# A change to a kernel

A Trainium2 kernel in raw Bass. Each change is traced through the code before it is run; then its result is given, and at the end why.

## The inputs

From the reference program:

~~~python
kernel_name = 'mk_xattn_ffn_d2_seqx_r8_5e05f7'
~~~

The reference program's inputs, by name, type and shape:

~~~text
x: float32 [128, 64, 128]
ctx_1024: float32 [128, 64, 128]
mask_BxS2_bf0: bool [128, 64]
L0_xattn_Wq: float32 [128, 128]
L0_xattn_bq: float32 [128]
L0_xattn_Wk: float32 [128, 128]
L0_xattn_bk: float32 [128]
L0_xattn_Wv: float32 [128, 128]
L0_xattn_bv: float32 [128]
L0_xattn_Wo: float32 [128, 128]
L0_xattn_bo: float32 [128]
L0_ffn_norm_scale: float32 [128]
L0_ffn_gate_w: float32 [32, 128]
L0_ffn_gate_b: float32 [32]
L0_ffn_w1: float32 [32, 256, 128]
L0_ffn_b1: float32 [32, 256]
L0_ffn_w2: float32 [32, 128, 128]
L0_ffn_b2: float32 [32, 128]
L1_xattn_Wq: float32 [128, 128]
L1_xattn_bq: float32 [128]
L1_xattn_Wk: float32 [128, 128]
L1_xattn_bk: float32 [128]
L1_xattn_Wv: float32 [128, 128]
L1_xattn_bv: float32 [128]
L1_xattn_Wo: float32 [128, 128]
L1_xattn_bo: float32 [128]
L1_ffn_gate_w: float32 [8, 128]
L1_ffn_w1: float32 [8, 352, 128]
L1_ffn_w3: float32 [8, 352, 128]
L1_ffn_w2: float32 [8, 128, 352]
~~~

## The kernel

This version passes the check below. Parts that the changes do not touch are left out, as marked.

~~~python
from contextlib import ExitStack
from functools import partial
import concourse.bass as bass
from concourse import mybir
F32 = mybir.dt.float32
BF16 = mybir.dt.bfloat16
F16 = mybir.dt.float16
I32 = mybir.dt.int32
U32 = mybir.dt.uint32
U8 = mybir.dt.uint8
ALU = mybir.AluOpType
ACT = mybir.ActivationFunctionType
AX = mybir.AxisListType
P = 128
B, S, D = 128, 64, 128
HEADS = 16
HD = D // HEADS
TOKENS = B * S
TILES = TOKENS // P
ITERS = TILES // 2
UNITS = 4
# ... lines 22 to 24 left out
E0, K0, F0 = 32, 4, 128
# ... lines 26 to 31 stand in the diff
ADDS_FROM = EARLY_GROUPS + 1
# ... lines 33 to 40 left out
    def __init__(self, m, c, base=0):
        self.m, self.c, self.base = m, c, base
        self.n = m * 2 + c
        self.half = m + c // 2
# ... lines 45 to 51 left out
    def __init__(self, m4, c, base=0):
# ... lines 53 to 60 left out
    eng.nop(nofuse=True)
def build(nc, a, out, ts, ys, bias_parts):
    with ExitStack() as ctx:
        def sb(name, shape, dt=F32):
            return ctx.enter_context(nc.sbuf_tensor(name, shape, dt))
        def sem(name):
            return ctx.enter_context(nc.semaphore(name))
        bank = [ctx.enter_context(nc.psum_tensor(f"bank{i}", [P, 512], F32)) for i in range(8)]
        X = sb("X", [P, TILES, D])
        token_of_slot = sb("token_of_slot", [P, SLOT_TILES[0]], I32)
        W = sb("W", [P, E0 * 3 * F0])
        top = sb("top", [P, TILES, 8])
        top_at = sb("top_at", [P, TILES, 8], U32)
        wts = sb("wts", [P, TILES, K1])
        pay = sb("pay", [P, TILES, 2 * K0])
# ... lines 76 to 101 stand in the diff
        def carve(width, dt=F32):
            lo = place[0]
            place[0] += width if dt in (F32, I32, U32) else (width + 1) // 2
            assert place[0] <= ARENA, place[0]
            v = arena[:, lo:place[0]]
            return v if dt == F32 else v.bitcast(dt)
# ... lines 108 to 112 left out
        W0a = W[:, 0:E0 * 256].rearrange("p (e f) -> p e f", e=E0)
        W0b = W[:, E0 * 256:E0 * 384].rearrange("p (e f) -> p e f", e=E0)
# ... lines 115 to 192 stand in the diff
                nc.vector.tensor_scalar(mask_rows[:].rearrange("b i s -> b (i s)"), mask_u8, MASKED, None,
# ... lines 194 to 200 stand in the diff
                dve.wait_ge(bo_split, 2)
                nc.vector.tensor_tensor(bo_r, bo_f, bo_p[0], ALU.subtract).then_inc(bo_split, 1)
                dve.wait_ge(bo_split, 3)
                nc.vector.tensor_copy(bo_p[1], bo_r).then_inc(bo_split, 1)
                dve.wait_ge(bo_split, 4)
                nc.vector.tensor_tensor(bo_p[2], bo_r, bo_p[1], ALU.subtract).then_inc(bo_split, 1)
                dve.wait_ge(bo_split, 5)
                for q in range(2):
                    nc.vector.tensor_scalar(bo3[q][:], bo_p[0][:, q * D:(q + 1) * D], ident[:, 0:1], None, ALU.mult
                                            ).then_inc(bo_split, 1)
                for c in (1, 2):
                    dve.wait_ge(bo_split, 5 + 2 * c)
# ... lines 213 to 232 stand in the diff
        ys_rows = ys.rearrange("(g c p) d -> g p c d", c=GROUP, p=P)
        x_in = [sem(f"x_in{q}") for q in range(2)]
        ctx_in = [sem(f"ctx_in{q}") for q in range(2)]
        t_stored = [sem(f"t_stored{q}") for q in range(2)]
        gathered = [sem(f"gathered{q}") for q in range(2)]
        weights_out = sem("weights_out")
# ... lines 239 to 244 left out
        def attention(layer):
# ... lines 246 to 270 left out
            gw = gate_w[:, E0:E0 + E1] if layer else gate_w[:, 0:E0]
            U_, O_, R_, M_, P_ = bank[0:4], bank[4], bank[5], bank[6], bank[7]
# ... lines 273 to 282 stand in the diff
                for n in range(ITERS - 4, ITERS + 4):
                    at(n)
            with nc.Block() as block:
                @block.sync
                def _(sp):
                    def load(i):
# ... lines 289 to 291 left out
                        if not layer:
                            sp.dma_start(tiles(X, i), x_rows[:, bass.ds(i.n * 2, 2), :]).then_inc(x_in[q], 16)
                        sp.dma_start(ctx_t[q].rearrange("p (i d) -> p i d", i=2),
                                     ctx_rows[:, bass.ds(i.n * 2, 2), :]).then_inc(ctx_in[q], 16)
                    def store(i):
                        sp.wait_ge(s["t_ready"], i.g + 1)
                        sp.dma_start(ts_rows[:, bass.ds(i.n * 2, 2), 0:D],
# ... lines 299 to 304 stand in the diff
                    with sp.Fori(STORE_LAG // 2, ITERS // 2) as m:
# ... lines 306 to 309 left out
                        store(Step(0, n, base))
# ... lines 311 to 317 stand in the diff
                        if k == 0 and i.n >= 2:
# ... lines 319 to 373 left out
                    def body(i, on):
# ... lines 375 to 378 left out
                            scale_inputs(ex)
# ... lines 380 to 385 stand in the diff
                            pool.wait_ge(s["keys"], nx.n + 1)
# ... lines 387 to 406 left out
                    if layer:
# ... lines 408 to 413 stand in the diff
                    def stats(i, st, mv, stats_sem, moments_sem):
# ... lines 415 to 528 left out
                    def body_with_sums(i, on):
# ... lines 530 to 550 left out
                        if on(-3):
# ... lines 552 to 558 stand in the diff
                        act.wait_ge(s["t_psum"], i.g * UNITS + r + 1)
# ... lines 560 to 576 left out
                    def place_values(i):
                        act.wait_ge(s["v_psum"], i.g + 1)
                        for u in range(2):
                            rows = slice(64 * u, 64 * u + 64)
# ... lines 581 to 619 left out
                    def body(i, on):
# ... lines 621 to 636 left out
                        if on(0) and layer:
                            act.wait_ge(s["mx_psum"], i.g + 1)
                            nc.scalar.activation(mxT, R_[:, 0:2 * P], ACT.Copy).then_inc(s["mx_here"], 1)
# ... lines 640 to 642 left out
                        if on(1) and layer:
# ... lines 644 to 654 stand in the diff
                            pe.wait_ge(s["probs"], i.g * UNITS)
# ... lines 656 to 658 left out
                        if not layer:
                            for r, b in tiles_rb:
                                rows = slice(32 * r, 32 * r + 32)
# ... lines 662 to 667 left out
                        for w in range(2):
                            for r, b in tiles_rb:
                                rows = slice(32 * r, 32 * r + 32)
# ... lines 671 to 746 left out
                    def next_values(i):
                        pe.wait_ge(s["qk"] if layer else s["queries"], i.n + 1)
                        for b in range(4):
                            for u in range(2):
                                last = nc.tensor.matmul(P_[64 * u:64 * u + 64, b * P:(b + 1) * P],
                                                        CX[i.par][:, b * S:(b + 1) * S], wv, start=True, stop=True)
# ... lines 753 to 758 stand in the diff
                        for w in range(2):
# ... lines 760 to 811 left out
                    def body_with_rotation(i, on):
# ... lines 813 to 843 left out
                        if on(2):
# ... lines 845 to 850 stand in the diff
        hot = sem("hot")
        ranks = sem("ranks")
        expo = sem("expo")
# ... lines 854 to 870 stand in the diff
            count = carve(E)
            count_i = carve(E, I32)
            padded = carve(E)
            pad_end = carve(E)
            shift = carve(E)
            diag = carve(E)
            my_end = carve(1)
            slot_f = carve(TILES * K)
            start_of_tile = carve(NT)
            ge = carve(NT, BF16)
            e_f = tile_e[:, 0:NT]
            word_f = carve(NT // GROUP)
# ... lines 883 to 897 stand in the diff
                    def link(ins):
# ... lines 899 to 927 stand in the diff
                    nc.vector.tensor_copy(count[:, 0:1], ends[:, 0:1])
                    link(nc.vector.tensor_tensor(count[:, 1:E], ends[:, 1:E], ends[:, 0:E - 1], ALU.subtract))
# ... lines 930 to 937 left out
                    link(nc.vector.tensor_tensor(diag[0:E, :], pad_end[0:E, :], ident[0:E, 0:E], ALU.mult))
# ... lines 939 to 957 stand in the diff
# ... lines 958 to 968 left out
                @block.scalar
# ... lines 970 to 989 stand in the diff
                                     ).then_inc(owner, 1)
                if not layer:
                    @block.sync
                    def _(sp):
                        sp.wait_ge(chain, weighed_at[0])
                        sp.dma_start(ts_rows[:, :, D:ROW], pay[:]).then_inc(weights_out, 16)
        hots_high, hots_low = sem("hots_high"), sem("hots_low")
        scaled = sem("scaled")
        summed = sem("summed")
        split = sem("split")
        def invert(layer):
            K = K1 if layer else K0
            NT = SLOT_TILES[layer]
            PAIRS = TILES // 2
# ... lines 1004 to 1013 stand in the diff
            ik = lambda v: v.rearrange("p (i k) -> p i k", k=K)
            with nc.Block() as block:
                if not layer:
                    assert place[0] <= ARENA - b12_words
                    @block.sync
                    def _(sp):
                        sp.wait_ge(b_moved, 5)
# ... lines 1021 to 1033 stand in the diff
                    nc.vector.tensor_scalar(ik(low_i), slot[:, :, 0:K], P - 1, None, ALU.bitwise_and
                                            ).then_inc(split, 1)
                    dve.wait_ge(split, 2 * layer + 1)
# ... lines 1037 to 1043 stand in the diff
                            dve.wait_ge(summed, n + base - 2)
                        for part, w, hot, done in ((low, P, hot_low, hots_low), (high, NT, hot_high, hots_high)):
                            nc.vector.tensor_tensor(
# ... lines 1047 to 1050 left out
                                ALU.is_equal).then_inc(done, 1)
                    def link(ins):
                        chained[0] += 1
                        ins.then_inc(chain, 1)
                        dve.wait_ge(chain, chained[0])
# ... lines 1056 to 1066 left out
                def _(act):
# ... lines 1068 to 1074 stand in the diff
                        if n >= 3:
# ... lines 1076 to 1084 left out
                def _(pe):
                    for n in range(PAIRS):
                        c = n % 3
                        g, in_g = n // (QUARTER // 2), n % (QUARTER // 2)
                        pe.wait_ge(hots_high, n + base + 1)
                        pe.wait_ge(scaled, n + base + 1)
                        for j in range(2):
                            for k in range(K):
                                last = nc.tensor.matmul(
                                    total[g][:, 0:NT],
                                    by_id[c].rearrange("p (i k s) -> p i k s", i=2, k=K)[:, j, k, :],
                                    hot_high[c].rearrange("p (i s k) -> p i s k", i=2, k=K)[:, j, :, k],
                                    start=in_g == 0 and j == 0 and k == 0,
                                    stop=in_g == QUARTER // 2 - 1 and j == 1 and k == K - 1)
                        last.then_inc(summed, 1)
# ... lines 1100 to 1197 left out
        def experts0():
            groups = SLOT_TILES[0] // GROUP
            place[0] = 0
            XE = [carve(GROUP * ROW) for _ in range(4)]
# ... lines 1202 to 1209 left out
                def _(pool):
                    for n in range(groups):
                        if n >= 4:
                            hold(pool, e["xt_psum"], n - 3)
                            hold(pool, e["weighed"], n - 3)
                        gather(pool, n, XE, slots_in)
                @block.sync
                def _(sp):
                    group_loop(sp, 0, groups, lambda m, c: store_results(sp, Step(m, c), YE))
                    for q in range(2):
                        sp.wait_ge(results_out[q], 16 * groups // 2)
# ... lines 1221 to 1273 left out
                def _(act):
                    def body(i, ahead, main, behind):
                        nx, pv = i.at(1), i.at(-1)
                        if ahead:
                            act.wait_ge(e["xt_psum"], nx.g + 1)
                            nc.scalar.activation(XT[nx.par], A_[nx.par][:, :], ACT.Copy).then_inc(e["xt"], 1)
                        if behind:
                            act.wait_ge(e["ht_psum"], pv.g + 1)
                            nc.scalar.activation(AT[pv.par], C_[:, :], ACT.Copy).then_inc(e["ht"], 1)
                        if main:
                            act.wait_ge(e["clipped"], i.g * 2 + 2)
                            nc.scalar.activation(AG[i.par], GL[i.par], ACT.Gelu_apprx_sigmoid).then_inc(e["gated"], 1)
                    pipeline(act, groups, 0, body)
# ... lines 1287 to 1329 left out
        def experts1():
# ... lines 1331 to 1333 left out
            XE = [carve(GROUP * ROW) for _ in range(WIDE_RING)]
# ... lines 1335 to 1344 left out
                def _(pool):
                    for n in range(groups):
                        if n >= WIDE_RING:
                            hold(pool, e["xt_psum"], n + base - WIDE_RING + 1)
                        gather(pool, n, XE, wide_in)
                    for r in range(2):
                        pool.wait_ge(results_out[r], 16 * (EARLY_GROUPS + base) // 2)
                    pool.nop(nofuse=True)
                    for n in range(EARLY // 2):
                        final_gather(pool, n, gb)
                    for r in range(2):
                        pool.wait_ge(results_out[r], 16 * (groups + base) // 2)
                    pool.nop(nofuse=True)
                    for n in range(EARLY // 2, ITERS):
                        final_gather(pool, n, gb)
                @block.sync
                def _(sp):
                    group_loop(sp, 0, ADDS_FROM - 1, lambda m, c: store_results(sp, Step(m, c, base), YE))
                    store_results(sp, Step(0, ADDS_FROM - 1, base), YE)
                    for n in range(ADDS_FROM, groups):
                        for k in steps(n):
                            final_store(sp, k, res)
                        store_results(sp, Step(0, n, base), YE)
                    for q in range(2):
                        sp.wait_ge(results_out[q], 16 * (groups + base) // 2)
                    for n in range(overlapped, ITERS):
                        final_store(sp, n, res)
                    for q in range(2):
                        sp.wait_ge(stored[q], 16 * ITERS // 2)
# ... lines 1374 to 1500 left out
def kernel(**inputs):
    import numpy as np
    import concourse.bacc as bacc
# ... lines 1504 to 1521 stand in the diff
    arrays["w2_0"] = np.ascontiguousarray(i["L0_ffn_w2"].transpose(2, 0, 1))
    arrays["w13_1"] = np.ascontiguousarray(
        np.concatenate([i["L1_ffn_w1"].transpose(2, 0, 1), i["L1_ffn_w3"].transpose(2, 0, 1)], axis=2))
# ... lines 1525 to 1543 stand in the diff
    ts = nc.dram_tensor("expert_rows", (TOKENS, ROW), F32, kind="Internal").ap()
    ys = nc.dram_tensor("slot_results", (SLOT_TILES[0] * P, D), F32, kind="Internal").ap()
    parts = nc.dram_tensor("bias_parts", (3, E0, 3 * F0), BF16, kind="Internal").ap()
# ... lines 1547 to 1549 left out
~~~

## The check

Each version is built for the chip and then run in the instruction-level simulator with its race detector on. The run must end, and the outputs must be finite and agree with the reference within bounds. A version can fail by a data race, a semaphore race, a deadlock, NaN or inf, wrong values, a read of memory that it has not written, or a refusal by the build. The simulator fills memory that was never written with NaN and refuses most reads of bytes that still belong to an earlier tile.

## Change 1, to the kernel above

~~~diff
--- before.py
+++ after.py
@@ -26,6 +26,9 @@
 E1, K1, F1 = 8, 2, 352
 F1_BLOCKS = [128, 128, 96]
 GROUP = 4
+FIXED = {"ident": P, "cos": S, "sin": S, "gate_w": E0 + E1, "max_to": 4 * S, "den_of": 64, "bias_t": 9, "head_of": 4,
+         "gate_b": E0, "bias_r": 2 * D}
+FLAG = 65536
 SLOT_TILES = [TOKENS * K0 // P + E0, TOKENS * K1 // P + 2 * E1]
 EARLY = 44
 EARLY_GROUPS = (EARLY * K1 + E1) // GROUP
@@ -76,26 +79,25 @@
         tile_e = sb("tile_e", [P, SLOT_TILES[0]])
         slot = sb("slot", [P, TILES, K0], I32)
         group_experts = sb("group_experts", [1, SLOT_TILES[0] // GROUP], I32)
-        ident = sb("ident", [P, P])
-        head_of = sb("head_of", [P, 4])
+        fixed = sb("fixed", [P, sum(FIXED.values())])
+        def part_of(name):
+            at = sum(list(FIXED.values())[:list(FIXED).index(name)])
+            return fixed[:, at:at + FIXED[name]]
+        ident, cos, sin, gate_w, max_to, den_of, bias_t, head_of, gate_b = (
+            part_of(n) for n in ("ident", "cos", "sin", "gate_w", "max_to", "den_of", "bias_t", "head_of", "gate_b"))
+        bias_r = part_of("bias_r").rearrange("p (l d) -> p l d", l=2)
         before = sb("before", [P, P], BF16)
+        rank_of = sb("rank_of", [P, K0 * P], BF16)
+        flags = sb("flags", [P, K0])
         ones_b = sb("ones_b", [P, P], BF16)
         seq_of = sb("seq_of", [P, P], BF16)
         mask_rows = sb("mask_rows", [P, TILES, S], BF16)
-        cos = sb("cos", [P, S])
-        sin = sb("sin", [P, S])
         ones_f = sb("ones_f", [P, 1])
         power = sb("power", [P, 4])
-        max_to = sb("max_to", [P, 4 * S])
-        den_of = sb("den_of", [P, 2 * 32])
         sel_of = sb("sel_of", [P, 512], BF16)
         mx = sb("mx", [P, 2 * P])
         bo3 = [sb(f"bo3_{q}", [P, D], BF16) for q in range(2)]
         Wm = sb("Wm", [P, 10, D])
-        bias_t = sb("bias_t", [P, 9])
-        bias_r = sb("bias_r", [P, 2, D])
-        gate_w = sb("gate_w", [P, E0 + E1])
-        gate_b = sb("gate_b", [P, E0])
         Vp = [sb(f"Vp{q}", [P, 16 * 96]) for q in range(2)]
         arena = sb("arena", [P, ARENA])
         place = [0]
@@ -115,78 +117,52 @@
         W1a = W[:, 0:E1 * 704].rearrange("p (e f) -> p e f", e=E1)
         W1b = W[:, E1 * 704:E1 * 1088].rearrange("p (e f) -> p e f", e=E1)
         expert_in = sem("expert_in")
-        const_in = sem("const_in")
+        const_in, wm_in = sem("const_in"), sem("wm_in")
         b_in, b_moved = sem("b_in"), sem("b_moved")
-        setup_dve = sem("setup_dve")
-        setup_pool = sem("setup_pool")
-        N_CONST = 35
-        wide_t = carve(P)
-        mask_u8 = arena[:, 256:256 + TILES * S // 4].bitcast(U8)
-        seq_f = arena[:, 4096:4096 + P]
-        sel_f = arena[:, 4352:4352 + 512]
-        bo_f, bo_r = arena[:, 7168:7168 + 2 * D], arena[:, 7680:7680 + 2 * D]
-        bo_p = [arena[:, at:at + D].bitcast(BF16) for at in (8192, 8448, 8704)]
+        setup_dve, setup_pool = sem("setup_dve"), sem("setup_pool")
         mask_zero = sem("mask_zero")
         bv_wo = sem("bv_wo")
         bo_split = sem("bo_split")
-        part_f, rest = (arena[0:E0, at:at + 3 * F0] for at in (5120, 5632))
-        parts = [arena[0:E0, at:at + 3 * F0 // 2].bitcast(BF16) for at in (6144, 6400, 6656)]
-        with nc.Block() as block:
-            @block.scalar
-            def _(act):
+        N_CONST = 2 + 2 * UNITS
+        def setup():
+            casts = carve(P + P + 512)
+            before_f, seq_f, sel_f = casts[:, 0:P], casts[:, P:2 * P], casts[:, 2 * P:2 * P + 512]
+            mask_u8 = carve(TILES * S // 4).bitcast(U8)
+            bo_f, bo_r = carve(2 * D), carve(2 * D)
+            bo_p = [carve(2 * D, BF16) for _ in range(3)]
+            part_f, rest = carve(3 * F0)[0:E0], carve(3 * F0)[0:E0]
+            parts = [carve(3 * F0, BF16)[0:E0] for _ in range(3)]
+            def load_constants(sp):
+                sp.dma_start(casts, a["casts"]).then_inc(const_in, 16)
+                sp.dma_start(fixed[:], a["fixed"]).then_inc(const_in, 16)
+                sp.wait_ge(mask_zero, 1)
+                for r in range(UNITS):
+                    sp.dma_start(mask_u8[32 * r:32 * r + 2].rearrange("b (i s) -> b i s", i=TILES),
+                                 a["mask"].rearrange("(i b) s -> b i s", b=2)).then_inc(const_in, 16)
+                    sp.dma_start(mask_u8[32 * r + 4:32 * r + 8].rearrange("b (i w s) -> b i w s", w=2, s=S)[:, :, 0, :],
+                                 a["mask"].rearrange("(i q) s -> q i s", q=4)).then_inc(const_in, 16)
+            def load_experts(sp, j):
+                es = slice(j * E0 // 4, (j + 1) * E0 // 4)
+                sp.dma_start(W0a[:, es, :], a["w1_0"][:, es, :]).then_inc(expert_in, 16)
+                sp.dma_start(W0b[:, es, :], a["w2_0"][:, es, :]).then_inc(expert_in, 16)
+            def store_bias_parts(sp):
+                for n, moved in enumerate((1, 3, 4)):
+                    sp.wait_ge(b_moved, moved)
+                    sp.dma_start(bias_parts[n], parts[n]).then_inc(b_in, 16)
+            def load_weights(act):
+                act.dma_start(Wm[:].rearrange("p w d -> p (w d)").rearrange("p (w d) -> p w d", w=10), a["proj"]
+                              ).then_inc(wm_in, 16)
                 act.dma_start(part_f[:, 0:2 * F0], a["b1_0"]).then_inc(b_in, 16)
                 act.dma_start(part_f[:, 2 * F0:3 * F0], a["L0_ffn_b2"]).then_inc(b_in, 16)
-                for n, moved in enumerate((1, 3, 4)):
-                    act.wait_ge(b_moved, moved)
-                    act.dma_start(bias_parts[n], parts[n]).then_inc(b_in, 16)
-                act.wait_ge(b_in, 80)
-            @block.sync
-            def _(sp):
-                row = lambda x: x.rearrange("(a n) -> a n", a=1).broadcast_to([P, D])
-                col = lambda x: x.rearrange("(n a) -> n a", a=1)
-                loads = [(ident[:], a["ident"]), (head_of[:], a["head_of"]), (wide_t, a["before"]),
-                         (cos[:], a["cos"]), (sin[:], a["sin"]), (gate_w[:, 0:E0], a["gate0"]),
-                         (gate_w[:, E0:E0 + E1], a["gate1"]),
-                         (Wm[:].rearrange("p w d -> p (w d)").rearrange("p (w d) -> p w d", w=10), a["proj"]),
-                         (gate_b[:], a["L0_ffn_gate_b"].rearrange("(a n) -> a n", a=1).broadcast_to([P, E0])),
-                         (max_to[:], a["max_to"]), (den_of[:], a["den_of"]),
-                         (sel_f, a["sel_of"])]
-                for n, name in enumerate(("L0_xattn_bq", "L0_xattn_bk", "L1_xattn_bq", "L1_xattn_bk", "bqr", "bkr",
-                                          "L0_xattn_bv", "L1_xattn_bv", "L0_ffn_norm_scale")):
-                    loads.append((bias_t[:, n:n + 1], col(a[name])))
-                for n, name in enumerate(("L0_xattn_bo", "L1_xattn_bo")):
-                    loads.append((bias_r[:, n, :], row(a[name])))
-                for r in range(UNITS):
-                    rows = slice(32 * r, 32 * r + 2)
-                    loads.append((mask_u8[rows].rearrange("b (i s) -> b i s", i=TILES),
-                                  a["mask"].rearrange("(i b) s -> b i s", b=2)))
-                    loads.append((mask_u8[32 * r + 4:32 * r + 8].rearrange("b (i w s) -> b i w s", w=2, s=S)[:, :, 0, :],
-                                  a["mask"].rearrange("(i q) s -> q i s", q=4)))
-                    loads.append((seq_f[rows], a["seq_of"]))
-                assert len(loads) == N_CONST
-                sp.wait_ge(mask_zero, 2)
-                for dst, src in loads:
-                    sp.dma_start(dst, src).then_inc(const_in, 16)
-                sp.dma_start(W0a, a["w1_0"]).then_inc(expert_in, 16)
-                sp.dma_start(W0b, a["w2_0"]).then_inc(expert_in, 16)
-            @block.vector
-            def _(dve):
-                nc.vector.memset(arena[:, 256:256 + TILES * S // 4], 0.0).then_inc(mask_zero, 1)
-                nc.vector.memset(seq_f, 0.0).then_inc(mask_zero, 1)
+            def fill(dve):
+                nc.vector.memset(mask_u8.bitcast(F32), 0.0).then_inc(mask_zero, 1)
+                nc.vector.memset(power[:], -0.5)
                 nc.vector.memset(ones_b[:], 1.0)
                 nc.vector.memset(ones_f[:], 1.0)
                 nc.vector.memset(mx[:], 0.0)
-                nc.vector.memset(power[:], -0.5)
-                dve.wait_ge(b_in, 32)
-                nc.vector.tensor_copy(parts[0], part_f).then_inc(b_moved, 1)
-                dve.wait_ge(b_moved, 1)
-                nc.vector.tensor_tensor(rest, part_f, parts[0], ALU.subtract).then_inc(b_moved, 1)
-                dve.wait_ge(b_moved, 2)
-                nc.vector.tensor_copy(parts[1], rest).then_inc(b_moved, 1)
-                dve.wait_ge(b_moved, 3)
-                nc.vector.tensor_tensor(parts[2], rest, parts[1], ALU.subtract).then_inc(b_moved, 1)
+            def convert(dve):
                 dve.wait_ge(const_in, 16 * N_CONST)
-                nc.vector.tensor_copy(before[:], wide_t)
+                nc.vector.tensor_copy(before[:], before_f)
                 nc.vector.tensor_copy(seq_of[:], seq_f)
                 nc.vector.tensor_copy(sel_of[:], sel_f)
                 nc.vector.tensor_scalar(gate_w[:, 0:E0], gate_w[:, 0:E0], bias_t[:, 8:9], None, ALU.mult)
@@ -194,7 +170,7 @@
                                         ALU.mult).then_inc(setup_dve, 1)
                 dve.wait_ge(bv_wo, 1)
                 nc.vector.tensor_tensor(bo_f.rearrange("p (l d) -> p l d", l=2),
-                                        bank[0][:, 0:2 * D].rearrange("p (l d) -> p l d", l=2), bias_r[:],
+                                        bank[0][:, 0:2 * D].rearrange("p (l d) -> p l d", l=2), bias_r,
                                         ALU.add).then_inc(bo_split, 1)
                 dve.wait_ge(bo_split, 1)
                 nc.vector.tensor_copy(bo_p[0], bo_f).then_inc(bo_split, 1)
@@ -213,20 +189,30 @@
                     for q in range(2):
                         nc.vector.scalar_tensor_tensor(bo3[q][:], bo_p[c][:, q * D:(q + 1) * D], ident[:, c:c + 1],
                                                        bo3[q][:], ALU.mult, ALU.add).then_inc(bo_split, 1)
-                dve.wait_ge(setup_dve, 1)
-                dve.wait_ge(bo_split, 11)
-            @block.tensor
-            def _(pe):
+                dve.wait_ge(b_in, 32)
+                nc.vector.tensor_copy(parts[0], part_f).then_inc(b_moved, 1)
+                dve.wait_ge(b_moved, 1)
+                nc.vector.tensor_tensor(rest, part_f, parts[0], ALU.subtract).then_inc(b_moved, 1)
+                dve.wait_ge(b_moved, 2)
+                nc.vector.tensor_copy(parts[1], rest).then_inc(b_moved, 1)
+                dve.wait_ge(b_moved, 3)
+                nc.vector.tensor_tensor(parts[2], rest, parts[1], ALU.subtract).then_inc(b_moved, 1)
+                for k in range(K0):
+                    nc.vector.memset(flags[:, k:k + 1], float((K0 - k) * FLAG))
+                    nc.vector.scalar_tensor_tensor(rank_of[:, k * P:(k + 1) * P], ident[:], float((K0 - k) * FLAG),
+                                                   before_f, ALU.mult, ALU.add)
+            def output_bias(pe):
                 pe.wait_ge(const_in, 16 * N_CONST)
+                pe.wait_ge(wm_in, 16)
                 for q in range(2):
                     last = nc.tensor.matmul(bank[0][:, q * D:(q + 1) * D], bias_t[:, 6 + q:7 + q].broadcast_to([P, P]),
                                             Wm[:, 4 * q + 3, :], start=True, stop=True)
                 last.then_inc(bv_wo, 1)
-            @block.gpsimd
-            def _(pool):
+            def clear_values(pool):
                 for q in range(2):
                     nc.gpsimd.memset(Vp[q][:], 0.0).then_inc(setup_pool, 1)
-                pool.wait_ge(setup_pool, 2)
+            return {f.__name__: f for f in (load_constants, load_experts, store_bias_parts, load_weights, fill, convert,
+                                            output_bias, clear_values)}
         x_rows = a["x"].rearrange("b s d -> (b s) d").rearrange("(i p) d -> p i d", p=P)
         ctx_rows = a["ctx_1024"].rearrange("b s d -> (b s) d").rearrange("(i p) d -> p i d", p=P)
         ts_rows = ts.rearrange("(i p) d -> p i d", p=P)
@@ -273,10 +259,13 @@
             base = layer * ITERS
             def tiles(buf, i):
                 return buf[:, bass.ds(i.n * 2, 2), :]
-            def bodies(eng, body):
+            constants = None if layer else setup()
+            def bodies(eng, body, rest=None):
                 at = lambda n: body(Step(0, n, base), lambda k: 0 <= n + k < ITERS)
                 for n in range(-4, 4):
                     at(n)
+                    if n == -2 and rest:
+                        rest(eng)
                 with eng.Fori(2, (ITERS - 4) // 2) as m:
                     for c in range(2):
                         body(Step(m, c, base), lambda k: True)
@@ -299,6 +288,12 @@
                                      t[i.par].rearrange("p (i d) -> p i d", i=2)).then_inc(t_stored[i.par], 16)
                     for n in range(STORE_LAG):
                         load(Step(0, n, base))
+                        if not layer and n == 0:
+                            constants["load_constants"](sp)
+                        if not layer and n >= 2:
+                            constants["load_experts"](sp, n - 2)
+                    if not layer:
+                        constants["store_bias_parts"](sp)
                     if layer:
                         sp.dma_start(W1a, a["w13_1"]).then_inc(expert_in, 16)
                         sp.dma_start(W1b, a["w2_1"]).then_inc(expert_in, 16)
@@ -311,7 +306,9 @@
                     for q in range(2):
                         sp.wait_ge(t_stored[q], 16 * (ITERS + base) // 2)
                     if layer:
-                        sp.wait_ge(expert_in, 64)
+                        sp.wait_ge(expert_in, 160)
+                    else:
+                        sp.wait_ge(b_in, 80)
                 @block.gpsimd
                 def _(pool):
                     def gather(i, k):
@@ -380,6 +377,8 @@
                         if on(1):
                             if not nx.first(2):
                                 pool.wait_ge(s["t_psum"], (nx.g - 1) * UNITS)
+                            if isinstance(nx.n, int) and nx.n == 0:
+                                pool.wait_ge(setup_dve, 1)
                             pool.nop(nofuse=True)
                             nc.gpsimd.tensor_copy(Mk[nx.par].rearrange("p (i s) -> p i s", i=2),
                                                   tiles(mask_rows, nx)).then_inc(s["mask_here"], 1)
@@ -408,6 +407,8 @@
                         for n in range(-5, ITERS + 4):
                             body_with_gathers(Step(0, n, base), lambda k: 0 <= n + k < ITERS)
                     else:
+                        constants["clear_values"](pool)
+                        pool.wait_ge(const_in, 16 * N_CONST)
                         bodies(pool, body)
                 @block.vector
                 def _(dve):
@@ -552,7 +553,9 @@
                             choose(p3)
                         if on(-1):
                             output_stats(pv)
-                    bodies(dve, body_with_sums if layer else body)
+                    if not layer:
+                        constants["fill"](dve)
+                    bodies(dve, body_with_sums if layer else body, None if layer else constants["convert"])
                 @block.scalar
                 def _(act):
                     def exps(i, r):
@@ -644,11 +647,19 @@
                             projections(nx)
                         if on(2) and not layer:
                             normalise(ex)
+                    if not layer:
+                        constants["load_weights"](act)
+                        act.wait_ge(const_in, 16 * N_CONST)
+                        act.wait_ge(setup_pool, 2)
+                        act.nop(nofuse=True)
                     bodies(act, body)
                 @block.tensor
                 def _(pe):
                     tiles_rb = [(r, b) for b in range(2) for r in range(UNITS)]
                     def scores(i):
+                        if not layer and isinstance(i.n, int) and i.n == 0:
+                            pe.wait_ge(setup_dve, 1)
+                            pe.wait_ge(bo_split, 1)
                         pe.wait_ge(s["kbd"], i.g + 1)
                         pe.wait_ge(s["rope"] if layer else s["queries"], i.n + 1)
                         if not i.first(1):
@@ -753,6 +764,8 @@
                         last.then_inc(s["v_psum"], 1)
                     def output(i):
                         pe.wait_ge(s["o_normed"], i.g + 1)
+                        if not layer and isinstance(i.n, int) and i.n == 0:
+                            pe.wait_ge(bo_split, 11)
                         nc.tensor.matmul(R_[:, 0:2 * D].rearrange("p (w d) -> p w d", w=2), ones_b[:],
                                          bo3[layer][:].unsqueeze(1).broadcast_to([P, 2, D]), start=True, stop=False,
                                          skip_group_check=True)
@@ -845,6 +858,8 @@
                             if on(1):
                                 pe.wait_ge(s["rot"], nx.n + 1)
                             inputs(ex)
+                    if not layer:
+                        constants["output_bias"](pe)
                     bodies(pe, body_with_rotation if layer else body)
         chain = sem("chain")
         chained = [0]
@@ -854,17 +869,24 @@
         at_least = sem("at_least")
         owner = sem("owner")
         slot_iota = sem("slot_iota")
+        counted = sem("counted")
+        def inverse_iotas(K, NT):
+            return carve(NT * K, F16), carve(TILES // 4)
         def slots(layer):
             E, K = (2 * E1, K1) if layer else (E0, K0)
             NT = SLOT_TILES[layer]
             TE = TILES * E
             chunks = TE // 512
             place[0] = 0
-            oh = [carve(TE, BF16) for _ in range(K)]
-            CT, INC, POS = (carve(TE) for _ in range(3))
+            iota_s, ids = inverse_iotas(K, NT)
+            oh = carve(TE * K, BF16)
+            CT, POS = carve(TE), carve(TE)
+            running = carve(TE + 1)
+            INC, since = running[:, 1:TE + 1], running[:, 0:TE]
             TMP = CT
-            iota_e = carve(E)
-            at_f = carve(TILES * K) if layer else None
+            iota_f, iota_e = carve(E * K, F16), carve(E * K, BF16)
+            at_b = carve(TILES * K, BF16)
+            top_slots = carve(TILES * 8)
             expw = carve(TILES * K)
             wsum = carve(TILES)
             wrec = carve(TILES)
@@ -883,15 +905,21 @@
             ie = lambda v: v.rearrange("p (i e) -> p i e", e=E)
             ei = lambda v: v.rearrange("p (e i) -> p e i", e=E)
             ik = lambda v: v.rearrange("p (i k) -> p i k", k=K)
-            at_k = ik(at_f) if layer else pay[:, :, K0:2 * K0]
             w_k = wts[:] if layer else pay[:, :, 0:K0]
             weighed_at = [0]
+            done_chunks = TILES * E0 // 512 if layer else 0
+            w = 512 // E
             with nc.Block() as block:
                 @block.gpsimd
                 def _(pool):
-                    nc.gpsimd.iota(iota_e, pattern=[[1, E]], base=0, channel_multiplier=0,
+                    nc.gpsimd.iota(iota_f, pattern=[[1, E], [0, K]], base=0, channel_multiplier=0,
                                    allow_small_or_imprecise_dtypes=True).then_inc(slot_iota, 1)
                     nc.gpsimd.iota(start_of_tile, pattern=[[P, NT]], base=0, channel_multiplier=0,
+                                   allow_small_or_imprecise_dtypes=True).then_inc(slot_iota, 1)
+                    pool.wait_ge(hot, done_chunks + chunks)
+                    nc.gpsimd.iota(iota_s, pattern=[[1, NT], [0, K]], base=0, channel_multiplier=0,
+                                   allow_small_or_imprecise_dtypes=True).then_inc(slot_iota, 1)
+                    nc.gpsimd.iota(ids, pattern=[[P, TILES // 4]], base=1, channel_multiplier=1,
                                    allow_small_or_imprecise_dtypes=True).then_inc(slot_iota, 1)
                 @block.vector
                 def _(dve):
@@ -899,29 +927,30 @@
                         chained[0] += 1
                         ins.then_inc(chain, 1)
                         dve.wait_ge(chain, chained[0])
-                    nc.vector.tensor_copy(at_k, top_at[:, :, 0:K])
+                    nc.vector.tensor_copy(ik(at_b), top_at[:, :, 0:K])
+                    if not layer:
+                        nc.vector.tensor_copy(pay[:, :, K0:2 * K0], top_at[:, :, 0:K])
                     link(nc.vector.tensor_tensor(ik(expw), top[:, :, 0:K],
                                                  top[:, :, 0:1].broadcast_to([P, TILES, K]), ALU.subtract))
                     dve.wait_ge(slot_iota, 4 * layer + 2)
+                    link(nc.vector.tensor_copy(iota_e, iota_f))
                     if layer:
-                        link(nc.vector.tensor_scalar(at_f[:, EARLY * K:], at_f[:, EARLY * K:], float(E1),
+                        link(nc.vector.tensor_scalar(at_b[:, EARLY * K:], at_b[:, EARLY * K:], float(E1),
                                                      None, ALU.add))
-                    for k in range(K):
-                        nc.vector.tensor_tensor(ie(oh[k]), iota_e.unsqueeze(1).broadcast_to([P, TILES, E]),
-                                                at_k[:, :, k:k + 1].broadcast_to([P, TILES, E]),
-                                                ALU.is_equal).then_inc(hot, 1)
+                    for c in range(chunks):
+                        nc.vector.tensor_tensor(
+                            oh[:, c * 512 * K:(c + 1) * 512 * K].rearrange("p (i e k) -> p i e k", i=w, k=K),
+                            iota_e.rearrange("p (e k) -> p e k", k=K).unsqueeze(1).broadcast_to([P, w, E, K]),
+                            ik(at_b)[:, c * w:(c + 1) * w, :].unsqueeze(2).broadcast_to([P, w, E, K]),
+                            ALU.is_equal).then_inc(hot, 1)
+                    nc.vector.memset(running[:, 0:1], 0.0)
                     dve.wait_ge(expo, layer + 1)
                     link(nc.vector.tensor_reduce(wsum, ik(expw), AX.X, ALU.add))
                     link(nc.vector.reciprocal(wrec, wsum))
                     link(nc.vector.tensor_tensor(w_k, ik(expw),
                                                  wrec.unsqueeze(2).broadcast_to([P, TILES, K]), ALU.mult))
                     weighed_at[0] = chained[0]
-                    dve.wait_ge(ranks, layer + 1)
-                    w = 512 // E
-                    for c in range(chunks):
-                        last = nc.vector.tensor_copy(ei(CT)[:, :, c * w:(c + 1) * w],
-                                                     bank[4 + c][:, :].rearrange("p (i e) -> p e i", e=E))
-                    link(last)
+                    dve.wait_ge(counted, done_chunks + chunks)
                     link(nc.vector.tensor_tensor_scan(INC, ones_f[:].broadcast_to([P, TE]), CT, 0.0,
                                                       ALU.mult, ALU.add))
                     ends = ei(INC)[:, :, TILES - 1]
@@ -939,19 +968,26 @@
                     link(nc.vector.tensor_reduce(my_end[0:E, :], diag[0:E, :], AX.X, ALU.add))
                     nc.vector.tensor_scalar(ge[0:E, :], start_of_tile[0:E, :], my_end[0:E, :], None,
                                             ALU.is_ge).then_inc(at_least, 1)
-                    link(nc.vector.tensor_tensor(INC, INC, CT, ALU.subtract))
-                    link(nc.vector.tensor_tensor(ei(INC), ei(INC), shift.unsqueeze(2).broadcast_to([P, E, TILES]),
+                    link(nc.vector.tensor_tensor(ei(since), ei(since), shift.unsqueeze(2).broadcast_to([P, E, TILES]),
                                                  ALU.add))
                     for c in range(chunks):
                         last = nc.vector.tensor_tensor(ie(POS)[:, c * w:(c + 1) * w, :],
                                                        bank[c][:, :].rearrange("p (i e) -> p i e", e=E),
-                                                       INC.rearrange("p (e i) -> p i e", e=E)[:, c * w:(c + 1) * w, :],
+                                                       since.rearrange("p (e i) -> p i e", e=E)[:, c * w:(c + 1) * w, :],
                                                        ALU.add)
                     link(last)
-                    for k in range(K):
-                        link(nc.vector.tensor_tensor(TMP, oh[k], POS, ALU.mult))
-                        link(nc.vector.tensor_reduce(ik(slot_f)[:, :, k], ie(TMP), AX.X, ALU.add))
-                    link(nc.vector.tensor_copy(slot[:, :, 0:K], ik(slot_f)))
+                    if layer:
+                        for k in range(K):
+                            link(nc.vector.tensor_tensor(TMP, oh.rearrange("p (n k) -> p n k", k=K)[:, :, k], POS,
+                                                         ALU.mult))
+                            link(nc.vector.tensor_reduce(ik(slot_f)[:, :, k], ie(TMP), AX.X, ALU.add))
+                        link(nc.vector.tensor_copy(slot[:, :, 0:K], ik(slot_f)))
+                    else:
+                        for i in range(TILES):
+                            last = nc.vector.max(top_slots[:, i * 8:(i + 1) * 8], POS[:, i * E:(i + 1) * E])
+                        link(last)
+                        link(nc.vector.tensor_tensor(slot[:], top_slots.rearrange("p (i m) -> p i m", m=8)[:, :, 0:K],
+                                                     flags[:].unsqueeze(1).broadcast_to([P, TILES, K]), ALU.subtract))
                     dve.wait_ge(owner, layer + 1)
                     rows = 1 if layer else P
                     link(nc.vector.tensor_scalar(e_f[0:rows, :], bank[7][0:rows, 0:NT], float(E - 1), None, ALU.min))
@@ -970,20 +1006,26 @@
                 def _(act):
                     act.wait_ge(chain, chained_before + 1)
                     nc.scalar.activation(expw, expw, ACT.Exp).then_inc(expo, 1)
+                    for c in range(chunks):
+                        act.wait_ge(ranks, done_chunks + c + 1)
+                        nc.scalar.activation(ei(CT)[:, :, c * w:(c + 1) * w],
+                                             bank[4 + c][:, :].rearrange("p (i e) -> p e i", e=E), ACT.Copy
+                                             ).then_inc(counted, 1)
                     if not layer:
-                        act.wait_ge(expert_in, 32)
+                        act.wait_ge(expert_in, 128)
                         flat = W[:, 0:E0 * 256]
                         nc.scalar.activation(flat, flat, ACT.Copy, scale=bias_t[:, 8:9])
                 @block.tensor
                 def _(pe):
-                    for k in range(K):
-                        pe.wait_ge(hot, layer * K0 + k + 1)
-                        for c in range(chunks):
-                            nc.tensor.matmul(bank[c][:, :], before[:], oh[k][:, 512 * c:512 * c + 512],
-                                             start=(k == 0), stop=(k == K - 1))
-                            last = nc.tensor.matmul(bank[4 + c][:, :], ones_b[:], oh[k][:, 512 * c:512 * c + 512],
+                    for c in range(chunks):
+                        pe.wait_ge(hot, done_chunks + c + 1)
+                        part = oh[:, c * 512 * K:(c + 1) * 512 * K].rearrange("p (n k) -> p n k", k=K)
+                        for k in range(K):
+                            nc.tensor.matmul(bank[c][:, :], before[:] if layer else rank_of[:, k * P:(k + 1) * P],
+                                             part[:, :, k], start=(k == 0), stop=(k == K - 1))
+                            last = nc.tensor.matmul(bank[4 + c][:, :], ones_b[:], part[:, :, k],
                                                     start=(k == 0), stop=(k == K - 1))
-                    last.then_inc(ranks, 1)
+                        last.then_inc(ranks, 1)
                     pe.wait_ge(at_least, layer + 1)
                     rows = 1 if layer else P
                     nc.tensor.matmul(bank[7][0:rows, 0:NT], ones_b[0:E, 0:rows], ge[0:E, :], start=True, stop=True
@@ -1004,10 +1046,9 @@
             QUARTER = TILES // 4
             base = layer * PAIRS
             place[0] = 0
+            iota_s, ids = inverse_iotas(K, NT)
             high_i, low_i = carve(TILES * K, I32), carve(TILES * K, I32)
             high, low = carve(TILES * K, F16), carve(TILES * K, F16)
-            iota_s = carve(NT * K, F16)
-            ids = carve(QUARTER)
             hot_low, by_id, hot_high = ([carve(2 * K * w, F16) for _ in range(3)] for w in (P, P, NT))
             offset, found = carve(NT), carve(NT)
             total = bank[0:4]
@@ -1021,13 +1062,7 @@
                         sp.dma_start(b12[0:3], bias_parts).then_inc(b_in, 16)
                         sp.wait_ge(weights_out, 16)
                         sp.wait_ge(b_in, 96)
-                        sp.wait_ge(expert_in, 32)
-                @block.gpsimd
-                def _(pool):
-                    nc.gpsimd.iota(iota_s, pattern=[[1, NT], [0, K]], base=0, channel_multiplier=0,
-                                   allow_small_or_imprecise_dtypes=True).then_inc(slot_iota, 1)
-                    nc.gpsimd.iota(ids, pattern=[[P, QUARTER]], base=1, channel_multiplier=1,
-                                   allow_small_or_imprecise_dtypes=True).then_inc(slot_iota, 1)
+                        sp.wait_ge(expert_in, 128)
                 @block.vector
                 def _(dve):
                     nc.vector.tensor_scalar(ik(high_i), slot[:, :, 0:K], 7, None, ALU.arith_shift_right)
@@ -1037,7 +1072,6 @@
                     nc.vector.tensor_copy(high, high_i)
                     nc.vector.tensor_copy(low, low_i).then_inc(split, 1)
                     dve.wait_ge(split, 2 * layer + 2)
-                    dve.wait_ge(slot_iota, 4 * layer + 4)
                     for n in range(PAIRS):
                         c = n % 3
                         if n >= 3:
@@ -1068,7 +1102,6 @@
                     if not layer:
                         nc.scalar.activation(b12_all, ones_f[:].broadcast_to([P, b12_words]), ACT.Copy, scale=0.0
                                              ).then_inc(b_moved, 1)
-                    act.wait_ge(slot_iota, 4 * layer + 4)
                     for n in range(PAIRS):
                         c = n % 3
                         act.wait_ge(hots_low, n + base + 1)
@@ -1504,18 +1537,12 @@
     from concourse.bass_utils import run_bass_kernel_spmd as run
     nc = bacc.Bacc("TRN2", target_bir_lowering=False, num_devices=1)
     i = {k: np.ascontiguousarray(v) for k, v in inputs.items()}
-    arrays = {k: i[k] for k in ("x", "ctx_1024", "L0_xattn_bq", "L0_xattn_bk", "L0_xattn_bv", "L0_xattn_bo",
-                                "L1_xattn_bq", "L1_xattn_bk", "L1_xattn_bv", "L1_xattn_bo",
-                                "L0_ffn_norm_scale", "L0_ffn_gate_b", "L0_ffn_b2")}
+    arrays = {k: i[k] for k in ("x", "ctx_1024", "L0_ffn_b2")}
     arrays["mask"] = i["mask_BxS2_bf0"]
     half = np.arange(D).reshape(HEADS, 2, HD // 2)[:, ::-1].reshape(-1)
     arrays["proj"] = np.ascontiguousarray(np.stack(
         [i["L0_xattn_" + n] for n in ("Wq", "Wk", "Wv", "Wo")] + [i["L1_xattn_" + n] for n in ("Wq", "Wk", "Wv", "Wo")]
         + [i["L1_xattn_Wq"][:, half], i["L1_xattn_Wk"][:, half]], axis=1))
-    arrays["bqr"] = np.ascontiguousarray(i["L1_xattn_bq"][half])
-    arrays["bkr"] = np.ascontiguousarray(i["L1_xattn_bk"][half])
-    arrays["gate0"] = np.ascontiguousarray(i["L0_ffn_gate_w"].T)
-    arrays["gate1"] = np.ascontiguousarray(i["L1_ffn_gate_w"].T)
     w1 = i["L0_ffn_w1"].reshape(E0, F0, 2, D).transpose(3, 0, 2, 1).reshape(D, E0, 2 * F0)
     arrays["w1_0"] = np.ascontiguousarray(w1)
     arrays["b1_0"] = np.ascontiguousarray(i["L0_ffn_b1"].reshape(E0, F0, 2).transpose(0, 2, 1).reshape(E0, 2 * F0))
@@ -1525,19 +1552,27 @@
     w2 = np.zeros((E1, D, 3 * P), np.float32)
     w2[:, :, :F1] = i["L1_ffn_w2"]
     arrays["w2_1"] = np.ascontiguousarray(w2.reshape(E1, D, 3, P).transpose(3, 0, 2, 1).reshape(P, E1, 3 * P))
-    arrays["ident"] = np.eye(P, dtype=np.float32)
-    arrays["before"] = np.triu(np.ones((P, P), np.float32), 1)
-    arrays["head_of"] = (np.arange(P)[:, None] // HD % 4 == np.arange(4)[None, :]).astype(np.float32)
-    arrays["max_to"] = -(np.arange(P)[:, None] % 32 == np.arange(4 * S)[None, :] // S).astype(np.float32)
-    arrays["den_of"] = (np.arange(64)[None, :] // 32 * 2 + np.arange(P)[:, None] // S
-                        == np.arange(64)[None, :] % 32 // HD).astype(np.float32)
-    arrays["sel_of"] = (np.arange(P)[:, None] % 32 - 4 == np.arange(512)[None, :] // P).astype(np.float32)
-    arrays["seq_of"] = (np.arange(P)[None, :] // S == np.arange(2)[:, None]).astype(np.float32)
     freq = (1.0 / np.float32(10000.0) ** (np.arange(0, HD, 2, dtype=np.float32) / np.float32(HD))).astype(np.float32)
     angle = (np.arange(S, dtype=np.float32)[None, :] * freq[np.arange(P) % (HD // 2)][:, None]).astype(np.float32)
     sign = np.where(np.arange(P) % HD < HD // 2, -1.0, 1.0).astype(np.float32)[:, None]
-    arrays["cos"] = np.cos(angle).astype(np.float32)
-    arrays["sin"] = (np.sin(angle) * sign).astype(np.float32)
+    seq_rows = np.zeros((P, P), np.float32)
+    for r in range(UNITS):
+        seq_rows[32 * r:32 * r + 2] = np.arange(P)[None, :] // S == np.arange(2)[:, None]
+    arrays["casts"] = np.ascontiguousarray(np.concatenate(
+        [np.triu(np.ones((P, P), np.float32), 1), seq_rows,
+         (np.arange(P)[:, None] % 32 - 4 == np.arange(512)[None, :] // P).astype(np.float32)], axis=1))
+    fixed = {"ident": np.eye(P), "cos": np.cos(angle), "sin": np.sin(angle) * sign,
+             "gate_w": np.concatenate([i["L0_ffn_gate_w"].T, i["L1_ffn_gate_w"].T], axis=1),
+             "max_to": -(np.arange(P)[:, None] % 32 == np.arange(4 * S)[None, :] // S).astype(np.float32),
+             "den_of": (np.arange(64)[None, :] // 32 * 2 + np.arange(P)[:, None] // S
+                        == np.arange(64)[None, :] % 32 // HD),
+             "bias_t": np.stack([i["L0_xattn_bq"], i["L0_xattn_bk"], i["L1_xattn_bq"], i["L1_xattn_bk"],
+                                 i["L1_xattn_bq"][half], i["L1_xattn_bk"][half], i["L0_xattn_bv"], i["L1_xattn_bv"],
+                                 i["L0_ffn_norm_scale"]], axis=1),
+             "head_of": np.arange(P)[:, None] // HD % 4 == np.arange(4)[None, :],
+             "gate_b": np.broadcast_to(i["L0_ffn_gate_b"], (P, E0)),
+             "bias_r": np.broadcast_to(np.concatenate([i["L0_xattn_bo"], i["L1_xattn_bo"]]), (P, 2 * D))}
+    arrays["fixed"] = np.ascontiguousarray(np.concatenate([fixed[n].astype(np.float32) for n in FIXED], axis=1))
     args = {n: nc.dram_tensor("in_" + n, v.shape, mybir.dt.from_np(v.dtype), kind="ExternalInput").ap()
             for n, v in arrays.items()}
     out = nc.dram_tensor("out_x", (B, S, D), F32, kind="ExternalOutput").ap()
~~~

### Trace

1. The hunks, in order.
- FIXED and FLAG = 65536 appear at module level.
- One tensor `fixed` replaces ten constants; `rank_of` and `flags` are new.
- The setup block becomes functions, with a new `wm_in` and N_CONST = 10.
- `bias_r[:]` becomes `bias_r`; the bias-part chain moves and `rank_of`/`flags` are filled.
- `bodies` gains `rest`, run after n == -2.
- SP loads constants and experts in quarters and stores the bias parts; the waits become 160 and 80.
- Pool, DVE, ACT and PE get their shares with waits on const_in, setup_dve, setup_pool and bo_split.
- `slots` gets one `oh` in (i, e, k) order, per-chunk `hot`/`ranks`/`counted`, `running`, `max` for layer 0, and both inverse iotas.
- `invert` loses its Pool block and two slot_iota waits.
- The host packs `casts` and `fixed`.

2. Host packing. FIXED sums to 128+64+64+40+256+64+9+4+32+256 = 917 columns. The concatenation goes `for n in FIXED`, and `part_of` sums the same order. Shapes match: gate_w 32+8, bias_t nine stacked vectors in the old column order, bias_r 256. `casts` is 128+128+512 = 768, cut at 128 and 256 as `before_f, seq_f, sel_f`. `seq_rows` fills rows 32r and 32r+1 and leaves zeros, as the memset and four loads did. The contents agree.

3. const_in. Two DMAs plus 2*4 mask DMAs give 10, so 16*10 = 160 is exactly the total. Each reader waits for the full total, so out-of-order DMA completion cannot satisfy it early. The mask DMAs wait `mask_zero` 1, incremented by DVE's first memset in `fill`, ahead of any DVE wait. Rows 32r..32r+1 and 32r+4..32r+7 are disjoint. No cycle starts here.

4. Can `convert` deadlock? DVE waits const_in 160, then `bv_wo`. PE runs `output_bias` before `bodies`, on const_in and `wm_in`; ACT issues the Wm load before its own waits. DVE then needs `b_in` 32, from two ACT DMAs issued at once. No wait inside `convert` needs Pool progress or an SP `load` after load(0). In `invert`, b_moved 5 and b_in 96 continue these totals. It terminates.

5. bo_split: add 1, copy 2, subtract 3, copy 4, subtract 5, two products 7, c=1 gives 9, c=2 gives 11. PE's `output` for step 0 waits 11, so bo3 is finished before its first use.

6. Bank 0 as scratch. `output_bias` writes bank[0]; DVE reads it in the add that raises bo_split to 1. The scores of step 0 wait bo_split 1 and setup_dve 1, and PE is in program order after that. Could another PE instruction write bank 0 earlier, at n = -3 to -1? U_ is bank[0:4] and `next_values` writes P_ = bank 7; the banks of `projections` and `inputs` are in omitted lines. Nothing printed shows a write there.

7. Readers of converted constants. setup_dve is on the mask_rows product, after the copies of before, seq_of, sel_of and the gate_w scaling on the same queue. Pool waits it before the Mk copy at nx.n == 0, and PE before scores(0). `i.n` is a Python int in the unrolled prologue, because Step(0, n) gives n. ACT waits const_in and setup_pool 2 before touching bias_t or Vp. DVE runs bodies -4, -3 and -2 before waiting const_in; these can only serve steps two or more ahead, and whether one reads `fixed` is in omitted lines. `power` is written by DVE before any of its statistics.

8. expert_in. `load_experts(sp, n - 2)` runs for n = 2..STORE_LAG-1. The waits of 128 need eight DMAs, so j = 0..3 and STORE_LAG = 6. Its definition is left out; quarters of E0 // 4 experts fit exactly that number. Layer 1 adds 32, giving the 160 waited.

9. Space. `setup` carves 768+1024+512+384+768+576 = 4032 words on top of attention's carves for layer 0. ARENA and those carves are omitted, so no total can be formed.

10. One-hot layout. Layer 0: E=32, K=4, TE=2048, four chunks, w=16. Chunk 0 writes oh[:, 0:2048] as [P,16,32,4]; iota_e is broadcast over i, at_b over e. Chunk 3 covers 6144:8192, tiles 48..63. PE views 512 x K and takes k with stride 4, the same (i, e) order per bank. Layer 1: w=32, two chunks. Indices up to 31 are exact in bf16 and fp16. at_b is written before the linked subtraction, whose wait covers it; iota_e is itself linked.

11. Counters in layer 1: done_chunks = 64*32//512 = 4, exactly what layer 0 left on hot, ranks and counted. slot_iota ends layer 0 at 4 and layer 1 waits 6. ACT still waits chained_before + 1, which remains the expw subtraction.

12. PSUM in `slots`. PE fills bank[c] and bank[4+c], then increments ranks on the chunk's last matmul. ACT reads bank 4+c while PE is on other banks. DVE waits counted 4 before the scan, so its later bank[c] reads follow all chunks. The bank[7] owner matmul waits at_least, after that scan, so ACT is done with bank 7. No collision.

13. Do the flags keep slots exact? rank_of[k] is (4-k)*65536 on the diagonal plus `before`, whose diagonal is zero; powers of two and 196608 are exact in bf16. The matmul adds the flag only to the token's own chosen expert. Slots stay below 288*128 = 36864 < 65536, so unselected entries rank under the four selected; the largest sum is below 2^24. `max` sorts descending, so position k carries flag 4-k, and `flags[:, k]` subtracts it.

14. running. INC is columns 1..TE, `since` is 0..TE-1 with column 0 cleared, so since[j] = INC[j-1] = INC[j] - CT[j]. `ends` is read for count before the in-place shift. Nothing is lost by removing the subtraction.

15. The inverse iotas. They are carved first in both functions from place 0 with the same widths, 576 and 16 words in layer 0, and nothing else in `slots` is carved there. They run on Pool, while `invert` reads them on DVE and ACT without a slot_iota wait. The order is then the end of the nc.Block. The all-engine barrier is described as drain plus wait on each engine, and the Trainium skill's PSUM page says a drain waits until the engine is idle. With that barrier at the block's end the iotas are complete; its emission is not printed, so this stays the main risk.

16. Weighing. Counts, layouts, exactness and bank order all come out consistent. What stays open is unseen: arena size, bank use in projections, early DVE reads. The riskiest new access is the read of `iota_s` in `invert`, closed by the block end between Pool's iota and the readers; after it, bank 0, closed by `pe.wait_ge(bo_split, 1)`. A pass is expected; the likeliest failure otherwise would be a data race.

Verdict before the run: it passes the check (chance of passing: 75 in 100).

### Result

The version passed the check.

## Why change 1 passed

A near version read memory that it had not written, or went out of bounds:

~~~text
RuntimeError: Attempt to read data for sbuf tensor fixed (id: 16) accessed memory that's uninitialized
~~~

From that version to this one:

~~~diff
--- before.py
+++ after.py
@@ -198,8 +198,8 @@
                 dve.wait_ge(b_moved, 3)
                 nc.vector.tensor_tensor(parts[2], rest, parts[1], ALU.subtract).then_inc(b_moved, 1)
-            for k in range(K0):
-                nc.vector.memset(flags[:, k:k + 1], float((K0 - k) * FLAG))
-                nc.vector.scalar_tensor_tensor(rank_of[:, k * P:(k + 1) * P], ident[:], float((K0 - k) * FLAG),
-                                               before_f, ALU.mult, ALU.add)
+                for k in range(K0):
+                    nc.vector.memset(flags[:, k:k + 1], float((K0 - k) * FLAG))
+                    nc.vector.scalar_tensor_tensor(rank_of[:, k * P:(k + 1) * P], ident[:], float((K0 - k) * FLAG),
+                                                   before_f, ALU.mult, ALU.add)
             def output_bias(pe):
                 pe.wait_ge(const_in, 16 * N_CONST)
~~~

The fill of `rank_of` could most easily have broken. It reads `ident[:]`, now a slice of `fixed`, and `before_f`, a slice of `casts`. Both arrive by the DMAs in `load_constants`, which add to `const_in`. In this version the `for k in range(K0):` loop sits inside `convert`, behind `dve.wait_ge(const_in, 16 * N_CONST)`. N_CONST is 10 and ten DMAs add 16 each, so 160 means that all of them have landed. `bodies` calls `convert` on DVE through `rest`, after n == -2.

In the near version the loop is indented one level less, so it belongs to `setup()` itself. It is emitted when `constants = None if layer else setup()` runs, before the attention Block is opened and before SP issues a constant DMA. The first `scalar_tensor_tensor` then reads `ident` unwritten, which fits the message naming `fixed` as uninitialized. The message does not name the instruction, but these are the only lines that differ. `before_f` would be unloaded there as well; no message shows that.

The rule comes from the message and the code: bytes must be written before they are read, and calling `setup()` should emit no instruction that reads them before they are loaded. The DMA page of the Trainium skill supplies the rest: only the full semaphore count shows that the data landed.

The trace in hindsight. The forecast was right. Step 3 decided the relevant order: 2 + 2*4 = 10 DMAs, 160 in all, and "Each reader waits for the full total". It did not name the `rank_of` loop as a reader. Step 13 checked that loop's values, not its place in `convert`, and step 16 ranked `iota_s` and bank 0 as riskier. Recounted: 917 columns, 4032 words, 288*128 = 36864, b_in 32 + 48 = 80.

Steps 6, 7, 8 and 9 rested partly on left-out lines (bank use, early DVE reads, STORE_LAG, ARENA); step 15 on a Block-end barrier that is not printed. The pass settles these doubts for the simulator, not for the chip.

To carry over. When setup code moves into functions that are called later, check by indentation that each emitted instruction lies inside the function holding the wait for its inputs, not in the enclosing body that runs when the functions are made.
